# A change to a kernel

A Trainium2 kernel in raw Bass. Each change is traced through the code before it is run; then its result is given, and at the end why.

## The inputs

From the reference program:

~~~python
kernel_name = 'mk_flamingo_gated_d2_seqx_r4_4bfe82'
~~~

The reference program's inputs, by name, type and shape:

~~~text
x: float32 [4, 1024, 256]
ctx_1024: float32 [4, 77, 256]
mask_BxS2_bf0: bool [4, 77]
g_xattn: float32 [2]
g_ffn: float32 [2]
L0_xattn_Wq_c: float32 [256, 256]
L0_xattn_bq_c: float32 [256]
L0_xattn_Wk_s: float32 [256, 256]
L0_xattn_bk_s: float32 [256]
L0_xattn_Wv_s: float32 [256, 256]
L0_xattn_bv_s: float32 [256]
L0_xattn_Wq_s: float32 [256, 256]
L0_xattn_bq_s: float32 [256]
L0_xattn_Wk_c: float32 [256, 256]
L0_xattn_bk_c: float32 [256]
L0_xattn_Wv_c: float32 [256, 256]
L0_xattn_bv_c: float32 [256]
L0_xattn_Wg: float32 [256, 512]
L0_xattn_bg: float32 [256]
L0_ffn_Wr: float32 [256, 8]
L0_ffn_Wi: float32 [8, 256, 256]
L0_ffn_Wo: float32 [8, 256, 256]
L1_xattn_W: float32 [256, 256]
L1_xattn_b: float32 [256]
L1_ffn_w1_w: float32 [1024, 256]
L1_ffn_w1_s: float32 [1024]
L1_ffn_w2_w: float32 [1024, 256]
L1_ffn_w2_s: float32 [1024]
L1_ffn_h1_w: float32 [1024, 1024]
L1_ffn_h1_s: float32 [1024]
L1_ffn_h2_w: float32 [1024, 1024]
L1_ffn_h2_s: float32 [1024]
L1_ffn_w3_w: float32 [256, 1024]
L1_ffn_w3_s: float32 [256]
~~~

## The kernel

This version passes the check below. Parts that the changes do not touch are left out, as marked.

~~~python
from contextlib import ExitStack
import numpy as np
import concourse.bass as bass
from concourse import mybir
F32 = mybir.dt.float32
F32R = mybir.dt.float32r
BF16 = mybir.dt.bfloat16
I32 = mybir.dt.int32
U8 = mybir.dt.uint8
U16 = mybir.dt.uint16
ALU = mybir.AluOpType
ACT = mybir.ActivationFunctionType
X = mybir.AxisListType.X
P = 128
B, S, D, L = 4, 1024, 256, 77
KC = D // P
JT = S // P
NT = B * JT
G = 4
NG = NT // G
GN = G * P
E = 8
HID = 1024
# ... lines 24 to 31 stand in the diff
TAKEN = 3.0e38
SCALE = float(D) ** -0.5
# ... lines 34 to 40 stand in the diff
UP_A = 0
def program(nc, d):
    ctx = ExitStack()
    with ctx:
        base = -(-nc.sbuf_base // 32) * 32
        room = {"x": (0, 32768), "small": (32768, 40960), "weights": (40960, 131072),
                "work": (131072, 212800)}
        cursor = {k: v[0] for k, v in room.items()}
        bytes_of = {U8: 1, U16: 2, BF16: 2}
        def place(region, name, shape, dt=F32, at=None):
            size = int(np.prod(shape[1:])) * bytes_of.get(dt, 4)
            size = -(-size // 32) * 32
            start = cursor[region] if at is None else at
            assert start + size <= room[region][1], (name, start + size)
            cursor[region] = start + size
            return nc.alloc_sbuf_tensor_at(name, shape, dt, offset=base + start)
        def sem(name):
            return ctx.enter_context(nc.semaphore(name))
        x = place("x", "x_residual", [P, NT, D])
# ... lines 60 to 76 left out
        lowsum = place("small", "low_half_sums", [P, NCHECK])
# ... lines 78 to 84 left out
        wi_at = cursor["weights"]
# ... lines 86 to 88 left out
        VVl = place("weights", "values_and_gate_low", [LP, B, 2 * D], F32R)
        KT = place("weights", "keys_T", [P, KC, BL], at=cursor["weights"] - B * 2 * D * 4)
        QT = place("weights", "queries_T", [P, KC, BL])
        VVh = place("weights", "values_and_gate_high", [LP, B, 2 * D], F32R,
                    at=cursor["weights"] - 2 * KC * BL * 4 + B * 2 * D * 4)
        IT = place("weights", "interpolation_T", [LP, S], F32R)
        IT_f = place("weights", "interpolation_T_loaded", [LP, S], at=cursor["weights"] - S * 4)
        mx2 = place("weights", "max_back", [L, 4])
        rs2 = place("weights", "sum_back", [L, 4])
        nm1 = place("weights", "neg_max", [P, JT])
        rs1 = place("weights", "sum_probs", [P, JT])
        ri1 = place("weights", "inv_sum", [P, JT])
        t2T = place("weights", "pooled_T", [P, KC, L])
        rgh = place("weights", "inv_sum_back_gated", [L, 1])
        bvg = place("weights", "value_bias_gate", [L, D])
        c1rep = place("weights", "score_bias_repeated", [2, G * L], F32R)
        oner = place("weights", "ones_rows", [2, P], F32R)
        th = place("weights", "gate_tanh", [P, 2, D], at=wi_at)
        ua = place("weights", "update_of_char2sub", [P, 2, D])
        ub = place("weights", "update_of_sub2char", [P, 2, D])
        P1Tl = place("weights", "probs_T_low", [LP, S], F32R)
# ... lines 110 to 129 stand in the diff
        aw = place("work", "attention_weights", [P, len(AW), KC, D])
        dead_at = cursor["work"]
        ctxT = place("work", "context_T", [P, KC, BL])
        E1 = place("work", "probs", [P, JT, L], at=cursor["work"] - KC * BL * 4)
        ctxr = place("work", "context", [L, B, D])
        VT = place("work", "values_T", [P, KC, BL])
        P2T = place("work", "probs_back_T", [P, JT, L], at=cursor["work"] - KC * BL * 4)
# ... lines 137 to 145 left out
        SSf = place("work", "sub2char_and_gate", [L, 2 * D], at=cursor["work"] - 4 * D * 4)
        cursor["work"] += 2 * D * 4
        c1f = place("work", "score_bias", [2, BL], at=cursor["work"] - 4 * D * 4)
# ... lines 149 to 156 left out
        c1row = place("work", "score_bias_rows", [2, BL], at=cursor["work"] - GN * 4)
# ... lines 158 to 167 left out
        pm = place("work", "expert_masked", [P, G, E])
        coef = place("work", "expert_weight", [P, 2, G, E])
        assert cursor["work"] <= wk + 4 * HC * GN * 4
# ... lines 171 to 177 stand in the diff
        hb_at = cursor["work"]
        hb_l = place("work", "hidden_b_low", [P, HC, GN], F32R)
        xd = place("work", "x_norm_d", [P, G, D], at=hb_at)
        assert hb_at + G * D * 4 <= dead_at and xt_at >= hb_at + G * D * 4
        hb_f = place("work", "hidden_b", [P, HC, GN], at=hb_at)
        ha_h = place("work", "hidden_a_high", [P, HC, GN], F32R, at=hb_at + HC * GN * 4)
        hal_at = cursor["work"]
        ha_l = place("work", "hidden_a_low", [P, HC, GN], F32R)
        ha_f = place("work", "hidden_a", [P, HC, GN], at=hal_at)
# ... lines 187 to 190 left out
        xdT_f = place("work", "x_norm_d_T", [P, KC, GN], at=xdl_at)
        ud_at = cursor["work"]
        ud = place("work", "update_d", [P, 2, D])
        xnc = place("work", "x_norm_c", [P, G, D], at=xdh_at)
        xpT = place("work", "x_projected_T", [P, KC, GN], at=xdh_at)
        xcT = place("work", "x_norm_c_T", [P, KC, GN], at=xdl_at)
        scT = place("work", "scores_c_T", [L, GN], at=xdl_at)
        PT = place("work", "probs_c_T", [L, GN], at=ud_at)
# ... lines 199 to 202 left out
        ps = ctx.enter_context(nc.psum_tensor("psum", [P, 8, 512], F32))
# ... lines 204 to 208 left out
        aw2_in = sem("map_weights_loaded")
        aw3_in = sem("other_weights_loaded")
        it_in = sem("interpolation_loaded")
# ... lines 212 to 220 stand in the diff
        zero_ready = sem("zero_rows_ready")
        dstep = sem("vector_step_done")
        pstep = sem("pool_step_done")
# ... lines 224 to 265 left out
        fin = sem("both_ways_in_psum")
        th_r = sem("gate_tanh_ready")
# ... lines 268 to 276 left out
        y_ps = sem("expert_outputs_in_psum")
# ... lines 278 to 290 left out
        xnc_r = sem("x_normalised_c_ready")
        xTc_r = sem("x_transposed_c_saved")
        xupc = sem("x_updated_c")
# ... lines 294 to 302 stand in the diff
        d1_ps = sem("mlp_first_in_psum")
        sil_r = sem("silu_ready")
        h_r = sem("gated_hidden_ready")
        d2_ps = sem("mlp_hidden_in_psum")
# ... lines 307 to 309 left out
        d4_ps = sem("mlp_output_in_psum")
# ... lines 311 to 317 left out
        def of(t, i, *rest):
            return t[:, bass.ds(i, 1)].rearrange("p o c -> p (o c)")
        class Steps:
# ... lines 321 to 330 left out
            def enter(self, i, per):
                self.first = self.start + self.n
                self.start, self.n, self.per = self.first + i * per, 0, per
            def leave(self, passes):
                assert self.n == self.per, (self.n, self.per)
                self.start, self.n = self.first + passes * self.per, 0
        def sum_banks(b, j):
            return (2, 3) if b == B - 1 else (j % 2, 2 + j % 2)
        def d_bank(c):
# ... lines 340 to 345 stand in the diff
            sp.dma_start(ctxT[:], d["ctxT"]).then_inc(ctx_in, 16)
            for t, n in ((cols, "cols"), (ident, "ident")):
                sp.dma_start(t[:], d[n]).then_inc(cols_in, 16)
            def load_x(b):
                sp.dma_start(x[:, b * JT:(b + 1) * JT, :], d["x"][b].rearrange("(p j) c -> p j c", p=P)
                             ).then_inc(x_in[b], 16)
            load_x(0)
            sp.dma_start(graw[:], d["gates"].partition_broadcast(P)).then_inc(small_in, 16)
            for t, n in ((ctxr, "ctx"), (maskT, "maskT"), (wr, "Wr"), (sc1, "scales")):
                sp.dma_start(t[:], d[n]).then_inc(small_in, 16)
            sp.dma_start(rows[:], d["rows"].partition_broadcast(L)).then_inc(small_in, 16)
            sp.dma_start(sc3[:], d["w3_s"].partition_broadcast(P)).then_inc(small_in, 16)
            sp.wait_ge(aw2_in, 16)
            sp.dma_start(wi[:], d["Wi"]).then_inc(exp_in, 16)
            sp.dma_start(wo[:], d["Wo"]).then_inc(exp_in, 16)
            for b in range(1, B):
                load_x(b)
# ... lines 363 to 384 stand in the diff
        @block.tensor
        def _(pe):
            mm = pe.matmul
            def transposes(src, slot, done):
                for k in range(KC):
                    last = pe.transpose(ps[:, slot, k * P:(k + 1) * P], src[:, k * P:(k + 1) * P], ident[:])
                last.then_inc(done, 1)
            def project(w, bank):
                for m in range(KC):
                    for k in range(KC):
                        last = mm(ps[:, bank + m, 0:BL], w[:, k, m * P:(m + 1) * P], ctxT[:, k, :],
                                  start=(k == 0), stop=(k == KC - 1))
                    last.then_inc(proj, 1)
            def score_map(w, src, bank):
                for m in range(KC):
                    for k in range(KC):
                        last = mm(ps[:, bank + m, 0:BL], wa(w)[:, k, m * P:(m + 1) * P], src[:, k, :],
# ... lines 402 to 413 left out
            def values(b):
# ... lines 415 to 418 left out
                bank = 2 + b % 2
# ... lines 420 to 512 left out
            def a_sum(b, j):
# ... lines 514 to 528 left out
                first, second = sum_banks(b, j)
# ... lines 530 to 535 left out
                mm(ps[:, second, 0:D], IT[:, t], SSl[:, b % 2, 0:D], start=False, stop=True).then_inc(fin, 1)
# ... lines 537 to 597 left out
            pe.wait_ge(ua_r, NT - JT)
            pe.wait_ge(ub_r, NT - JT)
            def b_turn(g, s, tiles):
                for j in tiles:
                    pe.wait_ge(xn_r, NT + 1 + j + G * g)
                    pe.wait_ge(xT_r, NT - 1 + j + G * g)
                    transposes(xn[:, s * G + j, :], j % 2, tp)
            def b_route_T(g, s):
                pe.wait_ge(xT_r, NT + G + G * g)
# ... lines 607 to 612 left out
            def b_route(g, before):
# ... lines 614 to 617 left out
                if before is not None:
                    pe.wait_ge(lg_r, before + 1)
# ... lines 620 to 622 left out
            def b_experts(g, s, i):
# ... lines 624 to 632 left out
                last.then_inc(y_ps, 1)
# ... lines 634 to 675 left out
            def b_pass(g, s, before):
                for i in range(G * E // 2):
                    b_experts(g, s, i)
                    if before is None and i % 2 == 0:
                        a_sum(B - 1, i // 2)
                    if i == 2:
                        b_turn(g + 1, 1 - s, (0, 1))
                    if i == 4:
                        b_turn(g + 1, 1 - s, (2, 3))
                    if i == 6:
                        b_route_T(g + 1, 1 - s)
                    if i == 9:
                        b_route(g + 1, g)
            def b_last_pass(g, s):
                for i in range(G * E // 2):
                    b_experts(g, s, i)
                    if i == 3:
                        pe.wait_ge(lg_r, NG)
# ... lines 694 to 709 left out
            b_pass(0, 0, None)
            pe.wait_ge(ua_r, NT)
            pe.wait_ge(ub_r, NT)
            with pe.Fori(0, NG // 2 - 1) as i:
                b_pass(2 * i + 1, 1, 2 * i)
# ... lines 715 to 725 stand in the diff
                    for i, (a, b) in enumerate(parts):
                        last = mm(o, a, b, start=(k == 0 and i == 0), stop=(k == n_k - 1 and i == len(parts) - 1))
                    return last
                def turn(n):
                    for pair in range(2):
                        pe.wait_ge(xn_r, 2 * NT + 2 * pair + 2 + G * n)
                        transpose_pair(xd, pair, tp)
                def hidden_ready(n, layer, k):
                    if short:
                        pe.wait_ge(lo_r, 3 * HC * n + HC * layer + k + 1)
                    elif layer == 0:
                        pe.wait_ge(h_r, HC * n + k + 1)
                    else:
                        pe.wait_ge(g_r, 2 * HC * n + HC * (layer - 1) + k + 1)
                def group(n, b):
                    pe.wait_ge(xT_r, 2 * NT + 2 + 2 * n)
# ... lines 742 to 767 stand in the diff
                            last.then_inc(d2_ps, 1)
                            if b is None:
                                continue
                            if layer == 0 and c == 1:
                                c_turn(n + 1)
                            if layer == 0 and c == 2:
                                c_project(n + 1)
                            if layer == 0 and c == 3:
                                c_scores_T(n + 1, b)
                            if layer == 0 and c == 4:
                                c_scores(n + 1)
                            if layer == 0 and c == 6:
                                c_probs_T(n + 1)
                            if layer == 1 and c == 0:
                                c_attend(n + 1, b)
                    if b is not None:
                        pe.wait_ge(xupc, 1 + G * n + 2 * G)
                    for j in range(G):
# ... lines 786 to 808 stand in the diff
            for first, end, done in ((0, 1, aw0_in), (1, 2, aw1_in), (2, 4, aw2_in), (4, len(AW), aw3_in)):
                act.dma_start(aw[:, first:end], d["aw"][:, first:end]).then_inc(done, 16)
            act.dma_start(w1t[:], d["w1T"]).then_inc(aw3_in, 16)
# ... lines 812 to 818 left out
            def values_high(b):
                act.wait_ge(val_v, 2 * b + 2)
                act.activation(VVh[0:L, b, :], vf[:, b % 2, :], ACT.Copy).then_inc(vh_r, 1)
            def expert(e):
                act.wait_ge(ex_ps, e + 1)
                act.activation(wexp_h[:, :, e * D:(e + 1) * D],
                               ps[:, (e + 2) % 4, :].rearrange("p (m c) -> p m c", m=KC), ACT.Copy).then_inc(ex_h, 1)
# ... lines 826 to 831 left out
            def a_exp_back(c):
                act.wait_ge(s2_b, c + 1)
                for h in range(2):
                    act.activation(P2[:, h * 512:(h + 1) * 512], ps[0:L, 6 + h, :], ACT.Exp, bias=mx2[:, 2:3],
                                   scale=1.0, accum_out=rs2[:, h:h + 1]).then_inc(p2_r, 1)
            def a_exp(c, tiles):
                for j in tiles:
                    if j % G == 0:
                        act.wait_ge(nm_r, 2 * c + (j // G + 1))
                    act.activation(E1[:, j, :], ps[:, 4 + j // G, (j % G) * L:(j % G + 1) * L], ACT.Exp,
                                   bias=nm1[:, j:j + 1], scale=1.0, accum_out=rs1[:, j:j + 1]).then_inc(e1_r, 1)
            def a_probs_back_T(c):
                for q in range(2):
                    act.wait_ge(p2t_ps, 2 * c + (q + 1))
                    act.activation(P2T[:, q * G:(q + 1) * G, :],
                                   ps[:, 6 + q, 0:G * L].rearrange("p (j c) -> p j c", j=G), ACT.Copy).then_inc(p2t_v, 1)
            def a_normalise_probs(c, q):
                act.wait_ge(ri_r, 2 * c + (q + 1))
                for j in range(q * G, (q + 1) * G):
                    act.activation(E1[:, j, :], E1[:, j, :], ACT.Copy, scale=ri1[:, j:j + 1]).then_inc(e1n, 1)
            def a_probs_T(c):
                for q in range(2):
                    act.wait_ge(p1t_ps, 2 * c + (q + 1))
                    act.activation(P1Th[0:L, q * GN:(q + 1) * GN], ps[0:L, 4 + q, :], ACT.Copy).then_inc(p1t_v, 1)
# ... lines 856 to 859 left out
            def a_sub2char(c):
                act.wait_ge(sf_v, 2 * c + 2)
                if c >= 2:
                    act.wait_ge(fin, (c - 1) * JT)
                act.activation(SSh[0:L, c % 2, :], SSf[0:L, :], ACT.Copy).then_inc(sh_r, 1)
            def a_sum(b, j):
                n = b * JT + j
                act.wait_ge(fin, n + 1)
# ... lines 868 to 870 left out
                act.activation(th[:, j % 2, :], ps[:, sum_banks(b, j)[0], D:2 * D], ACT.Tanh, scale=0.5).then_inc(th_r, 1)
# ... lines 872 to 888 left out
            act.activation(IT[:], IT_f[:], ACT.Copy).then_inc(it_r, 1)
# ... lines 890 to 895 left out
            for c in range(1, B):
# ... lines 897 to 913 left out
                a_normalise_probs(c, 1)
                a_sum(c - 1, 6)
                if c < B - 1:
# ... lines 917 to 934 stand in the diff
                    act.activation(xTh[:, s, :, j * P:(j + 1) * P],
                                   ps[:, j % 2, 0:D].rearrange("p (k c) -> p k c", k=KC), ACT.Copy
                                   ).then_inc(xh_r, 1)
            def b_logits(g):
                act.wait_ge(rt_ps, g + 1)
                act.activation(lgT[:], ps[0:E, 0, :], ACT.Copy).then_inc(rt_s, 1)
# ... lines 941 to 943 left out
            def c_turn(c):
                for pair in range(2):
                    act.wait_ge(tpc, 1 + pair + 2 * c)
                    act.activation(xcT[:, :, 2 * pair * P:(2 * pair + 2) * P],
                                   ps[:, pair, :].rearrange("p (k c) -> p k c", k=KC), ACT.Copy).then_inc(xTc_r, 1)
# ... lines 949 to 961 left out
            def c_probs_T(c):
                act.wait_ge(pt_ps, c + 1)
                act.activation(PT[:], ps[0:L, 2, :], ACT.Copy).then_inc(pt_r, 1)
            def b_pass(g, s):
                b_high(g, s, range(G))
                b_logits(g)
                b_exp(g)
            b_pass(0, 0)
# ... lines 970 to 975 left out
            for j in (3, 4, 5):
                a_sum(B - 1, j)
            b_exp(1)
# ... lines 979 to 1001 stand in the diff
            c_exp(0)
            c_probs_T(0)
            act.wait_ge(fl_ps, 1)
            act.activation(flag[:], ps[0:1, 1, 0:1], ACT.Copy).then_inc(fl_r, 1)
            def stage_d(short):
                def turn(n):
                    for pair in range(2):
                        act.wait_ge(tp, 2 * NT + 1 + pair + 2 * n)
                        dst, done = (xdT_h, xh_r) if short else (xdT_f, xT_r)
                        act.activation(dst[:, :, 2 * pair * P:(2 * pair + 2) * P],
                                       ps[:, pair, :].rearrange("p (k c) -> p k c", k=KC), ACT.Copy
                                       ).then_inc(done, 1)
                def high(c, full, part, ready, count):
                    if short:
                        act.wait_ge(ready, count)
                        act.activation(part[:, c, :], full[:, c, :], ACT.Copy).then_inc(hi_r, 1)
                def group(n, b):
                    for c in range(HC):
                        act.wait_ge(d1_ps, HC * n + c + 1)
                        act.activation(ha_f[:, c, :], ps[:, d_bank(c), :], ACT.Silu,
                                       scale=sc1[:, 0, c:c + 1]).then_inc(sil_r, 1)
                        if c >= 1:
                            high(c - 1, ha_f, ha_h, h_r, HC * n + c)
                    high(HC - 1, ha_f, ha_h, h_r, HC * n + HC)
                    for layer, (full, part) in enumerate(((hb_f, hb_h), (ha_f, ha_h))):
                        for c in range(HC):
                            q = 2 * HC * n + HC * layer + c + 1
                            act.wait_ge(d2_ps, q)
                            act.activation(full[:, c, :], ps[:, 6 + c % 2, :], ACT.Gelu,
                                           scale=sc1[:, 2 + layer, c:c + 1]).then_inc(g_r, 1)
                            high(c, full, part, g_r, q)
                            if b is None or layer:
                                continue
                            if c == 1:
                                c_turn(n + 1)
                            if c == 2:
                                c_project(n + 1)
                            if c == 3:
                                c_scores_T(n + 1, b)
                            if c == 5:
                                c_exp(n + 1)
                            if c == 6:
                                act.wait_ge(xupd, XUPD_A + G * n)
                                c_probs_T(n + 1)
# ... lines 1046 to 1065 stand in the diff
            st = Steps(dve, dstep)
            def wait_alone(s, value):
                if not isinstance(value, int):
                    dve.compute_val(value)
# ... lines 1070 to 1075 left out
            def aggregate(t0, n, k, done):
# ... lines 1077 to 1080 left out
                dve.tensor_copy(mv[:, bass.ds(t0, n), :], agg[:, k:k + n, :]).then_inc(done, 1)
            def normalise(tile, dst, done=xn_r):
                dve.tensor_scalar(dst, of(x, tile), mv[:, bass.ds(tile, 1), 0:1].rearrange("p o c -> p (o c)"),
                                  rstd[:, bass.ds(tile, 1)], ALU.subtract, ALU.mult).then_inc(done, 1)
# ... lines 1085 to 1087 left out
            dve.memset(lowsum[:], 0.0).then_inc(xupc, 1)
# ... lines 1089 to 1124 left out
            def score_maps():
                for n, (dst, bank) in enumerate(((A1, 4), (A2, 0))):
                    for m in range(KC):
                        dve.wait_ge(map_ps, 2 * n + m + 1)
                        dve.tensor_scalar(dst[:, m, :], ps[:, bank + m, 0:BL], SCALE, None, ALU.mult).then_inc(map_v, 1)
# ... lines 1130 to 1137 left out
            def values(b):
# ... lines 1139 to 1143 left out
                dve.scalar_tensor_tensor(vf[:, b % 2, 0:D], ps[0:L, 2 + b % 2, 0:D], gh[0:L, 0:1], row("bv_s"),
                                         ALU.mult, ALU.add).then_inc(val_v, 1)
# ... lines 1146 to 1184 left out
            def a_sub2char(c):
# ... lines 1186 to 1188 left out
                dve.scalar_tensor_tensor(SSf[0:L, 0:D], ps[0:L, 7, 0:D], rgh[:, 0:1], row("bv_c"),
                                         ALU.mult, ALU.add).then_inc(sf_v, 1)
                dve.scalar_tensor_tensor(SSf[0:L, D:2 * D], ps[0:L, 7, D:2 * D], rs2[:, 3:4], bvg[:],
                                         ALU.mult, ALU.add).then_inc(sf_v, 1)
# ... lines 1193 to 1202 left out
            def a_sum(b, j):
                q, n = j % 2, b * JT + j
                first, second = sum_banks(b, j)
                dve.wait_ge(th_r, n + 1)
# ... lines 1207 to 1293 left out
            def b_norm(g, s, tiles):
                dve.wait_ge(tp, NT - G + G * g)
# ... lines 1296 to 1330 left out
            def b_add(g, s, m):
                for h in range(2):
                    for i in (2 * m, 2 * m + 1):
                        j, pair = pair_of(i)
                        e = 2 * pair + h
                        if h == 0:
                            dve.wait_ge(y_ps, 4 * G * g + i + 1)
# ... lines 1338 to 1353 left out
            def c_batch(b):
                st.link(dve.tensor_copy(mcolb[:], mcol[:, bass.ds(b, 1)]))
                dve.tensor_copy(yTb[:], ypT[:, :, bass.ds(b * L, L)]).then_inc(yb_r, 1)
# ... lines 1357 to 1364 left out
            def c_update(c):
                dve.wait_ge(o_ps, G * c + G)
                st.link(dve.reciprocal(ric[:], ps[:, 0:G, D:D + 1].rearrange("p j o -> p (j o)")))
                for j in range(G):
                    t = G * c + j
                    dve.scalar_tensor_tensor(of(x, t), ps[:, j, 0:D], ric[:, j:j + 1], of(x, t),
                                             ALU.mult, ALU.add).then_inc(xupc, 1)
# ... lines 1372 to 1376 left out
            def check_weights():
                dve.wait_ge(ck_r, NCHECK)
                dve.tensor_reduce(lowcol[:], lowsum[:], X, ALU.add).then_inc(fl_v, 1)
            def b_pass(g, s, first=False):
                b_norm(g + 1, 1 - s, (0, 1))
                if not first:
                    b_end(g - 1)
                b_norm(g + 1, 1 - s, (2, 3))
                for m in range(G * E // 4):
                    if first:
                        a_sum(B - 1, m)
                        if m >= 2:
                            a_measure(B - 1, (m - 2,))
                    b_add(g, s, m)
                    if m == 0:
                        b_low(g + 1, 1 - s, (0, 1))
                    if m == 2:
                        b_low(g + 1, 1 - s, (2, 3))
                    if m == 3:
                        b_measure(g, 0)
                    if m == 5:
                        b_route(g + 1, 1 - s)
# ... lines 1399 to 1425 left out
            def stage_d(short):
                def low_turn(n):
                    if short:
                        for pair in range(2):
                            dve.wait_ge(xh_r, NT + 2 * n + pair + 1)
# ... lines 1431 to 1433 left out
                def low(c, full, part, rest, n_high):
# ... lines 1435 to 1438 left out
                def update(n, j):
                    dve.wait_ge(d4_ps, G * n + j + 1)
                    dve.wait_ge(xupd, XUPD_A - 1 + j + G * n)
                    dve.tensor_tensor(ud[:, j % 2, :], ps[:, 2 + j, 0:D], sc3[:], ALU.mult).then_inc(up_r, 1)
                def group(n, b, fetch):
                    if fetch:
                        c_batch(b)
                    for c in range(HC):
                        dve.wait_ge(sil_r, HC * n + c + 1)
                        dve.scalar_tensor_tensor(ha_f[:, c, :], ps[:, d_bank(c) + 1, :], sc1[:, 1, c:c + 1],
                                                 ha_f[:, c, :], ALU.mult, ALU.mult).then_inc(h_r, 1)
                        if c:
                            low(c - 1, ha_f, ha_h, ha_l, 3 * HC * n + c)
                    low(HC - 1, ha_f, ha_h, ha_l, 3 * HC * n + HC)
                    if b is not None:
                        c_norm(n + 1)
                    for layer, (full, part, rest) in enumerate(((hb_f, hb_h, hb_l), (ha_f, ha_h, ha_l))):
                        for c in range(HC):
                            low(c, full, part, rest, 3 * HC * n + HC * (layer + 1) + c + 1)
                            if b is None:
                                continue
                            if layer == 0 and c == 4:
                                c_max(n + 1)
                            if layer == 1 and c == 0:
                                c_update(n + 1)
                            if layer == 1 and c == 1:
                                c_stats(n + 1)
                    if b is not None:
                        dve.wait_ge(inv_c, n + 2)
                        dve.wait_ge(xd_free, n + 1)
                        norm(n + 1)
                    update(n, 0)
                    if b is not None:
                        low_turn(n + 1)
                    update(n, 1)
                    update(n, 2)
# ... lines 1475 to 1485 stand in the diff
            b_end(NG - 1)
            steps_before = st.start + st.n
            dve.wait_ge(fl_r, 1)
# ... lines 1489 to 1495 left out
        def _(pool):
            st = Steps(pool, pstep)
            def invert(t0, n, n_stats, ready=stats, done=inv):
                pool.wait_ge(ready, n_stats)
                v = mv[:, bass.ds(t0, n), 1:2].rearrange("p t o -> p (t o)")
                st.link(pool.tensor_tensor(veps[:, bass.ds(t0, n)], v, eps_t[:, 0:n], ALU.add))
                pool.tensor_tensor(rstd[:, bass.ds(t0, n)], veps[:, bass.ds(t0, n)], half_t[:, 0:n], ALU.pow
                                   ).then_inc(done, 1)
            pool.wait_ge(const_ready, 4)
            invert(0, JT, 2, stats_1, inv_1)
# ... lines 1506 to 1512 left out
            for b in range(B):
                if b + 2 < B:
                    invert((b + 2) * JT, JT, 2 * b + 6, stats_1, inv_1)
                for j in range(JT):
                    xt = of(x, b * JT + j)
                    pool.wait_ge(ua_r, b * JT + (j + 1))
                    st.link(pool.tensor_tensor(xt, xt, ua[:, j % 2, :], ALU.add))
                    pool.wait_ge(ub_r, b * JT + (j + 1))
                    pool.tensor_tensor(xt, xt, ub[:, j % 2, :], ALU.subtract).then_inc(xupd, 1)
                    if j == JT - 2:
                        invert(b * JT, G, 2 * b + 1)
                invert(b * JT + G, G, 2 * b + 2)
            invert(0, G, STATS_A + 1)
            invert(G, G, STATS_A + 2)
            with pool.Fori(2, NG - 1) as g:
                st.enter(g - 2, 1)
                invert(G * g, G, STATS_A + 1 + g)
# ... lines 1530 to 1553 stand in the diff
    lo = np.floor(pos).astype(np.int32)
    hi = np.minimum(lo + 1, L - 1)
    w = (pos - lo.astype(np.float32)).astype(np.float32)
    m = np.zeros((LP, S), np.float32)
    np.add.at(m, (lo, np.arange(S)), 1 - w)
    np.add.at(m, (hi, np.arange(S)), w)
    return np.ascontiguousarray(m.reshape(LP, P, JT).transpose(0, 2, 1).reshape(LP, S))
def kernel(**inputs):
    import concourse.bacc as bacc
    from concourse.bass_utils import run_bass_kernel_spmd as run
    a = {k: np.asarray(v) for k, v in inputs.items()}
    def chunks(w):
# ... lines 1566 to 1571 stand in the diff
               "Wq_c": a[pre + "Wq_c"], "Wk_c": a[pre + "Wk_c"], "Wv_cT": a[pre + "Wv_c"].T, "Wv_c": a[pre + "Wv_c"],
               "WgT0": wg[:, :D].T, "WgT1": wg[:, D:].T, "W1T": a["L1_xattn_W"].T}
    vectors = {n: a[pre + n] for n in COLS[:-1] + ["bg"]} | {"b1": a["L1_xattn_b"]}
# ... lines 1575 to 1577 left out
    arrays = {
        "x": a["x"],
        "aw": np.stack([chunks(weights[n]) for n in AW], 1),
        "w1T": chunks(weights["W1T"]),
        "ctxT": chunks(ctxt.reshape(B * L, D).T),
        "ctx": np.ascontiguousarray(ctxt.transpose(1, 0, 2)),
        "cols": np.stack([column(vectors[n]) for n in COLS], 1),
        "rows": np.stack([vectors[n] for n in ROWS]),
        "ident": np.eye(P, dtype=np.float32),
        "maskT": np.ascontiguousarray(mask.T),
        "Wr": chunks(a["L0_ffn_Wr"]),
        "scales": np.stack([column(a[f + n]) for n in ("w1_s", "w2_s", "h1_s", "h2_s")], 1),
        "gates": np.concatenate([a["g_xattn"], a["g_ffn"]]),
        "w3_s": a[f + "w3_s"],
# ... lines 1592 to 1599 stand in the diff
         for n, v in arrays.items()}
    d["out"] = nc.dram_tensor("out", (NG, P, G, D), F32, kind="ExternalOutput").ap()
    program(nc, d)
    r = run(nc, [{"in_" + n: v for n, v in arrays.items()}], core_ids=[0])
    out = r.results[0]["out"].reshape(B, JT // G, P, G, D).transpose(0, 2, 1, 3, 4)
    return np.ascontiguousarray(out.reshape(B, S, D))
~~~

## The check

Each version is built for the chip and then run in the instruction-level simulator with its race detector on. The run must end, and the outputs must be finite and agree with the reference within bounds. A version can fail by a data race, a semaphore race, a deadlock, NaN or inf, wrong values, a read of memory that it has not written, or a refusal by the build. The simulator fills memory that was never written with NaN and refuses most reads of bytes that still belong to an earlier tile. The race detector takes semaphore waits and drains, with what follows from them, as order. Queue order serves between TensorE's matmuls and transposes, except in the row-tile case below; on another engine it does not order a compute instruction's write after an earlier compute instruction's read, whatever the distance. It also counts as data races, when nothing orders them, two engines on one PSUM bank and 32-partition quadrant, reads included; two matmuls from different row tiles of one tiling mode into one bank and quadrant; and two Pool instructions in which different Q7 cores both read or both write the same 16 partitions, the cores being counted from each operand's start partition. A wait on an engine's compute instruction covers its earlier compute instructions. Most reads of SBUF or PSUM bytes last written under another tensor's name are refused, padding included.

## Change 1, to the kernel above

~~~diff
--- before.py
+++ after.py
@@ -24,8 +24,9 @@
 HC = HID // P
 BL = B * L
 NW = (2 * KC + 2 * HC) * HID + HC * D
-SLICE = 2048
-REST_SLICES = (NW - HC * HID) // SLICE
+PIECE = 1024
+RING = 6
+SLICE = PIECE
 NCHECK = NW // SLICE
 EPS = 1e-5
 FAR = -3.0e38
@@ -34,7 +35,6 @@
 LP = 96
 COLS = ["bk_s", "bq_s", "bv_s", "bv_c", "bq_c", "bk_c", "b1"]
 ROWS = ["bv_s", "bg", "bv_c"]
-REST = ["w1", "w2", "w3", "h1"]
 AW = ["Wk_sT", "Wq_sT", "Wq_c", "Wk_c", "Wv_sT", "WgT0", "Wv_cT", "WgT1", "Wv_c"]
 XUPD_A = NT
 STATS_A = 2 * B
@@ -110,20 +110,9 @@
         P1Th = place("weights", "probs_T_high", [LP, S], F32R, at=wo_at)
         SSh = place("weights", "sub2char_and_gate_high", [LP, 2, 2 * D], F32R)
         SSl = place("weights", "sub2char_and_gate_low", [LP, 2, 2 * D], F32R)
-        h2_at, rest_at = room["weights"][0], wi_at
-        n_h2, n_rest = HC * HID, NW - HC * HID
-        h2_raw = place("weights", "mlp_h2", [P, n_h2], at=h2_at)
-        h2_round = place("weights", "mlp_h2_rounded", [P, n_h2], F32R, at=h2_at)
-        rest_raw = place("weights", "mlp_rest", [P, n_rest], at=rest_at)
-        rest_round = place("weights", "mlp_rest_rounded", [P, n_rest], F32R, at=rest_at)
-        mlp_f, mlp_r, at = {}, {}, 0
-        for n, rows_k, width in (("w1", KC, HID), ("w2", KC, HID), ("h1", HC, HID), ("w3", HC, D)):
-            for into, t in ((mlp_f, rest_raw), (mlp_r, rest_round)):
-                into[n] = t[:, at:at + rows_k * width].rearrange("p (k c) -> p k c", k=rows_k)
-            at += rows_k * width
-        for into, t in ((mlp_f, h2_raw), (mlp_r, h2_round)):
-            into["h2"] = t[:].rearrange("p (k c) -> p k c", k=HC)
-        assert n_h2 * 4 <= wi_at - h2_at and n_rest % SLICE == 0 and n_h2 % SLICE == 0
+        ring_f = place("weights", "mlp_pieces", [P, RING, PIECE], at=wi_at)
+        ring_r = place("weights", "mlp_pieces_short", [P, RING, PIECE], F32R, at=wi_at)
+        assert NW % PIECE == 0
         wk = room["work"][0]
         rows = place("work", "bias_rows", [L, len(ROWS), D])
         aw_at = cursor["work"]
@@ -171,7 +160,7 @@
         xTh = place("work", "x_T_high", [P, 2, KC, GN], F32R, at=aw_at)
         assert cursor["work"] <= dead_at
         xTl = place("work", "x_T_low", [P, 2, KC, GN], F32R, at=xt_at)
-        h2_part = place("work", "mlp_h2_slice", [P, SLICE], at=dead_at)
+        part = place("work", "mlp_piece_to_examine", [P, 2, SLICE], at=dead_at)
         dump = place("work", "examined", [P, SLICE], BF16)
         assert dead_at >= aw_at + KC * GN * 8
         hb_h = place("work", "hidden_b_high", [P, HC, GN], F32R, at=wk)
@@ -212,9 +201,7 @@
         it_r = sem("interpolation_ready")
         x_in = [sem(f"x_loaded_{b}") for b in range(B)]
         exp_in = sem("expert_weights_loaded")
-        rest_in = sem("mlp_rest_loaded")
-        h2_in = sem("mlp_h2_loaded")
-        again_in = sem("mlp_weights_loaded_again")
+        ring_in = [sem(f"mlp_piece_loaded_{i}") for i in range(RING)]
         out_done = sem("output_stored")
         gate_ready = sem("gates_ready")
         const_ready = sem("constants_ready")
@@ -294,9 +281,7 @@
         stats_c = sem("ln_stats_c_ready")
         inv_c = sem("ln_rstd_c_ready")
         ck_r = sem("weights_slice_examined")
-        rd_r = sem("weights_slice_rounded")
-        part_in = sem("mlp_h2_slice_loaded")
-        h2_rd = sem("mlp_h2_slice_rounded")
+        part_in = [sem(f"piece_to_examine_loaded_{i}") for i in range(2)]
         fl_v = sem("low_half_sum_ready")
         fl_ps = sem("flag_in_psum")
         fl_r = sem("flag_ready")
@@ -340,6 +325,12 @@
             return 2 + 2 * (c % 2)
         def pair_of(i):
             return 2 * (i // E) + i % 2, i % E // 2
+        def piece_of(stage, c):
+            return {"w12": c // 2, "h1": 4 + c, "h2": 12 + c, "w3": 20 + c}[stage]
+        def slot_of(n, piece):
+            return (NCHECK * n + piece) % RING
+        def loads_of(n, piece):
+            return 16 * ((NCHECK * n + piece) // RING + 1)
         block = ctx.enter_context(nc.Block())
         @block.sync
         def _(sp):
@@ -363,22 +354,35 @@
             sp.wait_ge(fin, NT)
             sp.wait_ge(th_r, NT)
             sp.wait_ge(xupd, NT)
-            for i, examined in enumerate((0, 1, 4, 6)):
-                if i:
-                    sp.wait_ge(ck_r, examined)
-                rows_k = SLICE // HID
-                sp.dma_start(h2_part[:].rearrange("p (k c) -> p k c", k=rows_k),
-                             d["h2"][:, i * rows_k:(i + 1) * rows_k, :]).then_inc(part_in, 16)
-                if i == 0:
-                    for n in REST:
-                        sp.dma_start(mlp_f[n], d[n]).then_inc(rest_in, 16)
-            sp.wait_ge(y_ps, 4 * NT)
-            sp.dma_start(mlp_f["h2"], d["h2"]).then_inc(h2_in, 16)
-            with sp.Fori(0, NG) as n:
+            def piece_free(r):
+                n, piece = r // NCHECK, r % NCHECK
+                if piece < 4:
+                    sp.wait_ge(d1_ps, HC * n + 2 * piece + 2)
+                elif piece < 20:
+                    sp.wait_ge(d2_ps, 2 * HC * n + piece - 3)
+                else:
+                    sp.wait_ge(d4_ps, G * n + G)
+            def load_piece(r):
+                if r >= RING:
+                    piece_free(r - RING)
+                sp.dma_start(ring_f[:, r % RING, :], d["mlp"][r % NCHECK]).then_inc(ring_in[r % RING], 16)
+            def store(n):
                 sp.wait_ge(xupd, XUPD_A + G + n * G)
-                src = x[:, bass.ds(n * G, G), :]
-                dst = d["out"][bass.ds(n, 1)].rearrange("o p j c -> p (o j) c")
-                sp.dma_start(dst, src).then_inc(out_done, 16)
+                sp.dma_start(d["out"][n], x[:, n * G:(n + 1) * G, :]).then_inc(out_done, 16)
+            for r in range(RING):
+                load_piece(r)
+            for i in range(NCHECK):
+                if i >= 2:
+                    sp.wait_ge(ck_r, i - 1)
+                sp.dma_start(part[:, i % 2, :], d["mlp"][i]).then_inc(part_in[i % 2], 16)
+            for n in range(NG):
+                for piece in range(NCHECK):
+                    r = NCHECK * n + piece + RING
+                    if r < NCHECK * NG:
+                        load_piece(r)
+                    if n and piece == 4:
+                        store(n - 1)
+            store(NG - 1)
             sp.wait_ge(out_done, 16 * NG)
         N_SMALL = 7 * 16
         N_COLS = 2 * 16
@@ -715,11 +719,10 @@
                 b_pass(2 * i + 2, 0, 2 * i + 1)
             b_last_pass(NG - 1, 1)
             def stage_d(short):
+                ring = ring_r if short else ring_f
                 if short:
-                    w = mlp_r
                     xT, ha, hb = (xdT_h, xdT_l), (ha_h, ha_l), (hb_h, hb_l)
                 else:
-                    w = mlp_f
                     xT, ha, hb = (xdT_f,), (ha_f,), (hb_f,)
                 def product(o, stationary, moving, last_k, n_k, k):
                     parts = [(a, b) for a in stationary for b in moving]
@@ -742,26 +745,31 @@
                     for c in range(HC):
                         if c >= 2:
                             pe.wait_ge(h_r, HC * n + c - 1)
-                        elif not isinstance(n, int) or n:
+                        elif n:
                             pe.wait_ge(up_r, UP_A + G * n - 2 + 2 * c)
                         elif c:
                             pe.wait_ge(y_free, 4 * NT + 4)
-                        for name, bank in (("w1", d_bank(c)), ("w2", d_bank(c) + 1)):
+                        piece = piece_of("w12", c)
+                        if c % 2 == 0:
+                            pe.wait_ge(ring_in[slot_of(n, piece)], loads_of(n, piece))
+                        w = ring[:, slot_of(n, piece), :].rearrange("p (c m k o) -> p c m k o", c=2, m=2, k=KC)
+                        for m in range(2):
                             for k in range(KC):
-                                last = product(ps[:, bank, :], [w[name][:, k, c * P:(c + 1) * P]],
+                                last = product(ps[:, d_bank(c) + m, :], [w[:, c % 2, m, k, :]],
                                                [t[:, k, :] for t in xT], None, KC, k)
                         last.then_inc(d1_ps, 1)
                     for layer, (name, src) in enumerate((("h1", ha), ("h2", hb))):
-                        if short and layer:
-                            pe.wait_ge(h2_rd, n_h2 // SLICE)
                         for c in range(HC):
+                            piece = piece_of(name, c)
+                            pe.wait_ge(ring_in[slot_of(n, piece)], loads_of(n, piece))
+                            w = ring[:, slot_of(n, piece), :].rearrange("p (k o) -> p k o", k=HC)
                             q = 2 * HC * n + HC * layer + c
                             if layer or c >= 2:
                                 pe.wait_ge(g_r, q - 1)
                             for k in range(HC):
                                 if c == 0:
                                     hidden_ready(n, layer, k)
-                                last = product(ps[:, 6 + c % 2, :], [w[name][:, k, c * P:(c + 1) * P]],
+                                last = product(ps[:, 6 + c % 2, :], [w[:, k, :]],
                                                [t[:, k, :] for t in src], None, HC, k)
                                 if layer and c == HC - 1 and k == 1:
                                     last.then_inc(xd_free, 1)
@@ -786,23 +794,24 @@
                         if j == 1 and b is not None:
                             turn(n + 1)
                         for k in range(HC):
+                            piece = piece_of("w3", k // 4)
                             if j == 0:
+                                if k % 4 == 0:
+                                    pe.wait_ge(ring_in[slot_of(n, piece)], loads_of(n, piece))
                                 hidden_ready(n, 2, k)
+                            w = ring[:, slot_of(n, piece), :].rearrange("p (k o) -> p k o", k=4)
                             last = product(ps[:, 2 + j, 0:D], [t[:, k, j * P:(j + 1) * P] for t in ha],
-                                           [w["w3"][:, k, :]], None, HC, k)
+                                           [w[:, k % 4, :]], None, HC, k)
                         last.then_inc(d4_ps, 1)
                 turn(0)
-                group(0, 0)
-                with pe.Fori(0, NG // 2 - 1) as i:
-                    group(2 * i + 1, i + 1)
-                    group(2 * i + 2, i + 1)
+                for n in range(NG - 1):
+                    group(n, (n + 1) // 2)
                 group(NG - 1, None)
             pe.wait_ge(fl_r, 1)
             long = pe.value_load(flag[:].bitcast(I32))
             with pe.If(long == 0):
                 stage_d(True)
             with pe.Else():
-                pe.wait_ge(again_in, 16 * (len(REST) + 1))
                 stage_d(False)
         @block.scalar
         def _(act):
@@ -917,18 +926,13 @@
                     a_turn(c + 1, range(4, JT))
                 a_sum(c - 1, 7)
                 a_probs_T(c)
-            def examine(raw, column, before):
-                low = raw.bitcast(U16).rearrange("p (n h) -> p n h", h=2)[:, :, 0:1]
-                act.activation(dump[:], low.rearrange("p n o -> p (n o)"), ACT.Copy,
-                               accum_out=lowsum[:, bass.ds(column, 1)]).then_inc(ck_r, 1)
-                act.wait_ge(ck_r, before + 1)
-            def rest_slice(i, before):
-                part = slice(i * SLICE, (i + 1) * SLICE) if isinstance(i, int) else bass.ds(i * SLICE, SLICE)
-                examine(rest_raw[:, part], i, before)
-                act.activation(rest_round[:, part], rest_raw[:, part], ACT.Copy).then_inc(rd_r, 1)
-            def h2_slice(i, before):
-                act.wait_ge(part_in, 16 * i + 16)
-                examine(h2_part[:], REST_SLICES + i, before)
+            def examine(slices):
+                for i in slices:
+                    act.wait_ge(part_in[i % 2], 16 * (i // 2 + 1))
+                    low = part[:, i % 2, :].bitcast(U16).rearrange("p (n h) -> p n h", h=2)[:, :, 0:1]
+                    act.activation(dump[:], low.rearrange("p n o -> p (n o)"), ACT.Copy,
+                                   accum_out=lowsum[:, i:i + 1]).then_inc(ck_r, 1)
+                    act.wait_ge(ck_r, i + 1)
             def b_high(g, s, tiles):
                 for j in tiles:
                     act.wait_ge(tp, NT + 1 + j + G * g)
@@ -979,23 +983,10 @@
             a_sum(B - 1, 6)
             a_sum(B - 1, 7)
             b_pass(2, 0)
-            h2_slice(0, 0)
-            b_pass(3, 1)
-            act.wait_ge(rest_in, 16 * len(REST))
-            rest_slice(0, 1)
-            rest_slice(1, 2)
-            b_pass(4, 0)
-            h2_slice(1, 3)
-            rest_slice(2, 4)
-            b_pass(5, 1)
-            h2_slice(2, 5)
-            rest_slice(3, 6)
-            b_pass(6, 0)
-            h2_slice(3, 7)
-            rest_slice(4, 8)
-            b_pass(7, 1)
-            rest_slice(5, 9)
-            rest_slice(6, 10)
+            examine(range(0, 3))
+            for g in range(3, NG):
+                b_pass(g, g % 2)
+                examine(range(4 * g - 9, min(4 * g - 5, NCHECK)))
             c_turn(0)
             c_project(0)
             c_scores_T(0, 0)
@@ -1046,20 +1037,14 @@
                     if b is not None:
                         turn(n + 1)
                 turn(0)
-                group(0, 0)
-                with act.Fori(0, NG // 2 - 1) as i:
-                    group(2 * i + 1, i + 1)
-                    group(2 * i + 2, i + 1)
+                for n in range(NG - 1):
+                    group(n, (n + 1) // 2)
                 group(NG - 1, None)
             act.wait_ge(fl_r, 1)
             long = act.value_load(flag[:].bitcast(I32))
             with act.If(long == 0):
                 stage_d(True)
             with act.Else():
-                act.wait_ge(rd_r, REST_SLICES)
-                act.wait_ge(h2_rd, n_h2 // SLICE)
-                for n in REST + ["h2"]:
-                    act.dma_start(mlp_f[n], d[n]).then_inc(again_in, 16)
                 stage_d(False)
         @block.vector
         def _(dve):
@@ -1475,11 +1460,8 @@
                     update(n, 3)
                 low_turn(0)
                 group(0, 0, False)
-                with dve.Fori(0, NG // 2 - 1) as i:
-                    st.enter(i, D_STEPS)
-                    group(2 * i + 1, i + 1, True)
-                    group(2 * i + 2, i + 1, False)
-                st.leave(NG // 2 - 1)
+                for n in range(1, NG - 1):
+                    group(n, (n + 1) // 2, n % 2 == 1)
                 group(NG - 1, None, False)
             dve.wait_ge(inv_c, 1)
             norm(0)
@@ -1530,24 +1512,17 @@
             st.leave(NG - 3)
             invert(0, G, 1, stats_c, inv_c)
             invert(G * (NG - 1), G, STATS_A + NG)
-            pool.wait_ge(h2_in, 16)
-            for i in range(n_h2 // SLICE):
-                part = slice(i * SLICE, (i + 1) * SLICE)
-                pool.tensor_copy(h2_round[:, part], h2_raw[:, part]).then_inc(h2_rd, 1)
             def add(n):
                 for j in range(G):
                     pool.wait_ge(up_r, UP_A + 1 + G * n + j)
                     xt = of(x, G * n + j)
                     pool.tensor_tensor(xt, xt, ud[:, j % 2, :], ALU.add).then_inc(xupd, 1)
-            with pool.Fori(0, NG - 1) as n:
-                st.enter(n, 1)
+            for n in range(NG - 1):
                 invert(G * n + G, G, n + 2, stats_c, inv_c)
                 add(n)
-            st.leave(NG - 1)
             add(NG - 1)
 INV_A = 2 * B
 B_STEPS = 2 * (1 + G + 1 + G + 5 + G * E // 2 + 2 * G)
-D_STEPS = 1 + 2 * (1 + 2 * G)
 def interpolation():
     pos = (np.arange(S, dtype=np.float32) + np.float32(0.5)) * np.float32(L / S) - np.float32(0.5)
     pos = np.clip(pos, np.float32(0), np.float32(L - 1))
@@ -1566,6 +1541,12 @@
         return np.ascontiguousarray(w.reshape(-1, P, w.shape[-1]).transpose(1, 0, 2))
     def column(v):
         return np.ascontiguousarray(v.reshape(-1, P).T)
+    def pieces(weights):
+        w1, w2, h1, h2, w3 = weights
+        first = np.stack([w1, w2], 1).reshape(P, 2, KC, HC // 2, 2, P).transpose(3, 0, 4, 1, 2, 5)
+        hidden = [w.reshape(P, HC, HC, P).transpose(2, 0, 1, 3) for w in (h1, h2)]
+        last = w3.reshape(P, 2, HC // 2, D).transpose(1, 0, 2, 3)
+        return np.concatenate([w.reshape(-1, P, PIECE) for w in [first] + hidden + [last]])
     pre = "L0_xattn_"
     wg = a[pre + "Wg"]
     weights = {"Wk_sT": a[pre + "Wk_s"].T, "Wq_sT": a[pre + "Wq_s"].T, "Wv_sT": a[pre + "Wv_s"].T,
@@ -1592,8 +1573,7 @@
         "interp": interpolation(),
         "Wi": np.ascontiguousarray(a["L0_ffn_Wi"].transpose(2, 0, 1).reshape(KC, P, E, D).transpose(1, 0, 2, 3)),
         "Wo": np.ascontiguousarray(a["L0_ffn_Wo"].transpose(1, 0, 2).reshape(KC, P, E, D).transpose(1, 0, 2, 3)),
-        "w1": chunks(a[f + "w1_w"].T), "w2": chunks(a[f + "w2_w"].T),
-        "h1": chunks(a[f + "h1_w"].T), "h2": chunks(a[f + "h2_w"].T), "w3": chunks(a[f + "w3_w"].T),
+        "mlp": pieces([chunks(a[f + n + "_w"].T) for n in ("w1", "w2", "h1", "h2", "w3")]),
     }
     nc = bacc.Bacc("TRN2", target_bir_lowering=False, num_devices=1)
     d = {n: nc.dram_tensor("in_" + n, v.shape, mybir.dt.from_np(v.dtype), kind="ExternalInput").ap()
~~~

### Trace

1. Hunks in order.
   - Constants: `SLICE` 2048→1024, `RING = 6`; `REST_SLICES` and `REST` go.
   - Weights region: `h2_raw`, `h2_round`, `rest_raw` and `rest_round` become `ring_f` (F32) and `ring_r` (F32R), both at `wi_at`.
   - `part` replaces `h2_part` at `dead_at`.
   - Semaphores: `ring_in[6]` and `part_in[2]` come; `rest_in`, `h2_in`, `again_in`, `rd_r` and `h2_rd` go.
   - `piece_of`, `slot_of`, `loads_of` are added.
   - Sync queue: ring loads, examination loads, unrolled stores.
   - TensorE: weights come from the ring, loop unrolled.
   - ScalarE: `examine` changes, the rounding copies go, the reload goes.
   - VectorE and Pool: unrolled; Pool's h2 rounding goes.
   - Host: `pieces` and `d["mlp"]`.

2. Counts. `NW` = (4 + 16)·1024 + 8·256 = 22528, so `NCHECK` = 22 and `NW % PIECE == 0` holds. Pieces are w12 0..3, h1 4..11, h2 12..19, w3 20..21, 22 in all. The ring takes 6·1024·4 = 24576 bytes from `wi_at`. The old rest tensor took (4096 + 8192 + 2048)·4 = 57344 bytes there, so the ring ends earlier. `part` takes 8192 bytes, as `h2_part` did, and `dump` halves. `lowsum` grows from 44 to 88 bytes, 32 more after padding; the "small" total depends on unprinted lines, and the growth is slight.

3. Are the ring's bytes dead when the first loads go out? They are issued after `sp.wait_ge(fin, NT)`, `th_r` and `xupd` at NT, the gate that also stood before the old rest loads. The new range lies inside the old one, so those three waits cover it.

4. Ring recycling on the sync queue. r = 0..5 load with no wait. r = 6 needs piece 0 free: `d1_ps` ≥ 2, the increment after c = 1, which is the last reader of piece 0. r = 10 frees piece 4: `d2_ps` ≥ 1, after h1 c = 0. For n = 3, piece 12 asks `d2_ps` ≥ 48 + 9 = 57, the first h2 chunk. Pieces 20 and 21 ask `d4_ps` ≥ 4n + 4, after all four j. Each wait follows the last TensorE read. Each slot has its own semaphore with one load in flight, so 16·(use + 1) in `loads_of` is unambiguous. The Trainium skill's DMA page asks for exactly this, one semaphore per slot in flight and the full 16.

5. Can the stores deadlock the ring? `store(n - 1)` sits after r = 22n + 10, whose own wait is `d2_ps` ≥ 16n + 1. It then waits for group n−1's `xupd`, which needs `up_r` from `update(n - 1, j)`; those products used pieces of the previous group, already loaded. Nothing it waits on needs a later load. For n = 7, loads stop at r = 175 and `store(NG - 1)` waits for the last adds. No cycle.

6. Examination. ScalarE runs slices 0..2, then for g = 3: 3..6, g = 4: 7..10, 5: 11..14, 6: 15..18, 7: 19..21. That is 22, which `check_weights` awaits. Load i waits `ck_r` ≥ i − 1, so slice i−2 is read before its half is overwritten; `part_in[i % 2]` at 16·(i//2 + 1) matches. This closes.

7. Host layout. w12: `transpose(3, 0, 4, 1, 2, 5)` gives (pair, p, c, m, k, o), read as `"p (c m k o)"`. Hidden: (c, p, k, o), read as `"p (k o)"`. w3: (half, p, k, o), read with `k % 4`. All agree.

8. Unrolled loops. `(n + 1) // 2` for n = 0..6 gives 0,1,1,2,2,3,3, and fetch is true for n = 1, 3, 5, as in the old two-body loop. The printed loops no longer need `D_STEPS`; lines 1489 to 1495 are left out and cannot be checked for another use.

9. Who writes `ring_r`? TensorE uses `ring = ring_r if short else ring_f`, then `w = ring[:, slot_of(n, piece), :]`. The only writer of these bytes is `sp.dma_start(ring_f[:, r % RING, :], d["mlp"][r % NCHECK])`, under the name `ring_f`. Before the change, `act.activation(rest_round[:, part], rest_raw[:, part], ACT.Copy)` and `pool.tensor_copy(h2_round[:, part], h2_raw[:, part])` rewrote the bytes under the F32R name, in place. Both are deleted, with no replacement in the diff. Every other printed F32R weight or operand has its producer: `IT` from `IT_f`, `VVh` from `vf`, `xdT_h`, `wexp_h`.

10. Is that read reached? `stage_d(True)` runs when `long == 0`, which is the case when the low 16 bits of all 22 slices sum to zero. The weights come with separate scales `w1_s`, `w2_s`, `h1_s`, `h2_s`, `w3_s`, so they look quantised with few significant bits, and the short path is the designed one; the generator itself is not printed. Then group 0, c = 0, piece 0, slot 0 reads `ring_r[:, 0, :]` after `ring_in[0]` ≥ 16. Those bytes were last written as `ring_f`. The check refuses most reads of bytes last written under another tensor's name, and `ring_r` was never written under its own.

11. Might the build object first? An F32R matmul operand whose tensor has no rounding producer could be rejected by a builder rule, since float32r is a distinct type here; the Trainium skill does not say so. It remains a lesser possibility. Were the weights not short, only `ring_f` would be read and the version could pass.

12. Weighing. Recycling, examination, stores and host layout hold. The one fault is the `ring_r` read without a write under that name, met at the first matmul of the short MLP on every schedule. The forecast is a refused read in the simulator, with a build refusal as second choice.

Verdict before the run: it reads memory that it has not written, or goes out of bounds (chance of passing: 9 in 100).

### Result

The version read memory that it had not written, or went out of bounds.

~~~text
RuntimeError: Attempt to read data for sbuf tensor mlp_pieces_short_101 (id: 58) accessed memory that's potentially conflicting with
  - mlp_pieces_100 (line 56, 
~~~

## Trying a fix

Steps 9 and 10 found this fault. The message, cut after `line 56`, names `mlp_pieces_short_101`, the tensor `ring_r`, as read, and `mlp_pieces_100`, the tensor `ring_f`, as the conflicting owner. A repair must write each piece under the F32R name before TensorE reads it; Pool, which rounded h2 before, can.

~~~diff
--- before.py
+++ after.py
@@ -283,4 +283,5 @@
         ck_r = sem("weights_slice_examined")
         part_in = [sem(f"piece_to_examine_loaded_{i}") for i in range(2)]
+        ring_rd = sem("mlp_piece_rounded")
         fl_v = sem("low_half_sum_ready")
         fl_ps = sem("flag_in_psum")
@@ -721,4 +722,9 @@
             def stage_d(short):
                 ring = ring_r if short else ring_f
+                def piece_ready(n, piece):
+                    if short:
+                        pe.wait_ge(ring_rd, NCHECK * n + piece + 1)
+                    else:
+                        pe.wait_ge(ring_in[slot_of(n, piece)], loads_of(n, piece))
                 if short:
                     xT, ha, hb = (xdT_h, xdT_l), (ha_h, ha_l), (hb_h, hb_l)
@@ -752,5 +758,5 @@
                         piece = piece_of("w12", c)
                         if c % 2 == 0:
-                            pe.wait_ge(ring_in[slot_of(n, piece)], loads_of(n, piece))
+                            piece_ready(n, piece)
                         w = ring[:, slot_of(n, piece), :].rearrange("p (c m k o) -> p c m k o", c=2, m=2, k=KC)
                         for m in range(2):
@@ -762,5 +768,5 @@
                         for c in range(HC):
                             piece = piece_of(name, c)
-                            pe.wait_ge(ring_in[slot_of(n, piece)], loads_of(n, piece))
+                            piece_ready(n, piece)
                             w = ring[:, slot_of(n, piece), :].rearrange("p (k o) -> p k o", k=HC)
                             q = 2 * HC * n + HC * layer + c
@@ -798,5 +804,5 @@
                             if j == 0:
                                 if k % 4 == 0:
-                                    pe.wait_ge(ring_in[slot_of(n, piece)], loads_of(n, piece))
+                                    piece_ready(n, piece)
                                 hidden_ready(n, 2, k)
                             w = ring[:, slot_of(n, piece), :].rearrange("p (k o) -> p k o", k=4)
@@ -1518,8 +1524,23 @@
                     xt = of(x, G * n + j)
                     pool.tensor_tensor(xt, xt, ud[:, j % 2, :], ALU.add).then_inc(xupd, 1)
-            for n in range(NG - 1):
-                invert(G * n + G, G, n + 2, stats_c, inv_c)
-                add(n)
-            add(NG - 1)
+            def round_pieces(n):
+                for r in range(NCHECK * n, NCHECK * (n + 1)):
+                    pool.wait_ge(ring_in[r % RING], 16 * (r // RING + 1))
+                    pool.tensor_copy(ring_r[:, r % RING, :], ring_f[:, r % RING, :]).then_inc(ring_rd, 1)
+            def stage_d(short):
+                for n in range(NG):
+                    if short:
+                        round_pieces(n)
+                    if n < NG - 1:
+                        invert(G * n + G, G, n + 2, stats_c, inv_c)
+                    add(n)
+            pool.wait_ge(fl_r, 1)
+            long = pool.value_load(flag[:].bitcast(I32))
+            steps_before = (st.start, st.n)
+            with pool.If(long == 0):
+                stage_d(True)
+            st.start, st.n = steps_before
+            with pool.Else():
+                stage_d(False)
 INV_A = 2 * B
 B_STEPS = 2 * (1 + G + 1 + G + 5 + G * E // 2 + 2 * G)
~~~

Each short-path read now follows a Pool write of the whole slot under the F32R name, and a reload still follows TensorE's last read. Pool rounds all 22 pieces of group n before `invert` for n + 1; piece 21 needs only `d2_ps` at 16n + 12, which depends on no later Pool work. The new risks are the branch on Pool, the step count restored between its arms through the partly unprinted `Steps`, and faults hidden by the first one. Chance of passing: 77 in 100.

The patched version passed the check.

The pass confirms the cause and the patch together; no hunk was tested alone, and it was not run on a chip. It cures the fault by restoring a conversion of every piece. It gives up the copy-free use of loaded pieces, and Pool now finishes a group's copies before `invert` and `add`. "needs only `d2_ps` at 16n + 12" is false for n ≥ 1: `store(n - 1)`, earlier on the sync queue, also waits for `xupd`. The step count rested on the left-out `Steps`.

## Why change 1 failed

The rule comes from the check: most reads of bytes last written under another tensor's name are refused, even where both names stand for the same bytes. Before the change the in-place copies into `rest_round` and `h2_round` met it, and they also did the conversion to float32r.

On a chip (not run) likely only the checker objects. The loads are ordered by `ring_in`, and this path needs `long == 0`, apparently zero low halves in every weight, so rounding should change little. How float32r rounds is not shown, so this is not settled.

The trace in hindsight. The forecast was right. Step 9 decided it, with step 10 showing that the read is reached. Recounted and holding: 22 pieces, 24576 ring bytes, 57 for piece 12 of group 3, 176 loads in all, examination slices up to 21. One sentence is too strong: step 9's "The only writer of these bytes" passes over `th`, also placed `at=wi_at` and written earlier by `act.activation(th[:, j % 2, :], ...)`. The ring's load is still the last writer, so the conclusion stands.

Step 9's "Every other printed F32R weight or operand has its producer" goes beyond the print: no printed line writes `c1rep` or `oner`. Step 10 guessed that the weights are short, and some of the lines that compute the flag are left out; the message settles that the short path ran. Step 11's doubt is settled too: the build accepted the operand. Step 8 leaned on left-out lines for `D_STEPS`, and step 3 on the old gate. The trace named no second fault, and the patched version showed none under this check; its run did not take the long path.

To carry over. When a change deletes a copy between two overlapping tensors, check who still writes the bytes under the name that the next reader uses. If a DMA is to do the conversion to float32r, it must be issued from GpSimd.
